# A change to a kernel

A Trainium2 kernel in raw Bass. Each change is traced through the code before it is run; then its result is given, and at the end why.

## The inputs

From the reference program:

~~~python
kernel_name = 'mk_perceiver_d2_seqx_r2_e4c3b0'
~~~

The reference program's inputs, by name, type and shape:

~~~text
x: float32 [1, 512, 512]
ctx_1024: float32 [1, 8192, 512]
mask_BxS2_bk0: bool [1, 8192]
mask_Bx1xSxS2_ik1: int32 [1, 1, 512, 8192]
L0_xattn_Wq: float32 [512, 512]
L0_xattn_bq: float32 [512]
L0_xattn_Wkv: float32 [1024, 512]
L0_xattn_bkv: float32 [1024]
L0_xattn_qn_w: float32 [32]
L0_xattn_qn_b: float32 [32]
L0_xattn_kn_w: float32 [32]
L0_xattn_kn_b: float32 [32]
L0_xattn_Wo: float32 [512, 512]
L0_xattn_bo: float32 [512]
L0_attn_w_qkv: float32 [512, 1536]
L0_attn_b_qkv: float32 [1536]
L0_attn_w_out: float32 [512, 512]
L0_attn_b_out: float32 [512]
L0_ffn_router: float32 [512, 8]
L0_ffn_W1: float32 [8, 512, 2048]
L0_ffn_W2: float32 [8, 2048, 512]
L1_xattn_Wq: float32 [512, 512]
L1_xattn_bq: float32 [512]
L1_xattn_Wk: float32 [512, 512]
L1_xattn_bk: float32 [512]
L1_xattn_Wv: float32 [512, 512]
L1_xattn_bv: float32 [512]
L1_xattn_Wo: float32 [512, 512]
L1_xattn_bo: float32 [512]
L1_attn_cantor_coords: float32 [1024]
L1_attn_Wq: float32 [512, 512]
L1_attn_Wk: float32 [512, 512]
L1_attn_Wv: float32 [512, 512]
L1_attn_Wo: float32 [512, 512]
L1_attn_bo: float32 [512]
L1_ffn_Wg: float32 [512, 8]
L1_ffn_W1: float32 [8, 512, 1024]
L1_ffn_W2: float32 [8, 1024, 512]
~~~

## The kernel

This version passes the check below. Parts that the changes do not touch are left out, as marked.

~~~python
import numpy as np
import concourse.bass as bass
from concourse import mybir
F32 = mybir.dt.float32
F32R = mybir.dt.float32r
BF16 = mybir.dt.bfloat16
I32 = mybir.dt.int32
U8 = mybir.dt.uint8
U32 = mybir.dt.uint32
ALU = mybir.AluOpType
ACT = mybir.ActivationFunctionType
AX = mybir.AxisListType
S, D, H, HD = 512, 512, 16, 32
SK, KT, NT = 8192, 128, 64
CHT = 4
# ... lines 16 to 24 left out
class Queue:
    def __init__(self, name):
        self.name, self.items, self.stack = name, [], []
    def __call__(self, fn, tok=None, n=1):
        self.items.append(("op", fn, tok, n))
    def take(self, tok, n=1):
        assert tok.to == self.name, (tok.name, tok.to, self.name)
        self.items.append(("take", tok, n))
# ... lines 33 to 35 left out
    def give(self, tok, n=1):
        self.items.append(("give", tok, n))
    def load(self, reg, src, lo, hi):
        self.items.append(("load", reg, src, lo, hi))
    def begin(self, kind, *what):
        self.stack.append((self.items, kind, what))
        self.items = []
    def end(self):
        body = self.items
        self.items, kind, what = self.stack.pop()
# ... lines 46 to 48 left out
    def _run(self, e, items, R):
        for it in items:
            if it[0] == "op":
                ins = it[1](e, R)
                if it[2] is not None:
# ... lines 54 to 60 left out
            elif it[0] == "load":
# ... lines 62 to 69 left out
def constants():
    p = np.arange(128)
    f = np.float32
    parts = {}
    parts["ident"] = np.eye(128, dtype=f)
    parts["identb"] = parts["ident"]
    c = np.arange(128)
    bs = np.zeros((128, 4, 128), f)
    bk = np.zeros((128, 4, 128), f)
# ... lines 79 to 88 stand in the diff
        og[:, g, 8 * g:8 * g + 8] = 1
    parts["og"] = og.reshape(128, 128)
    parts["up"] = (p[:, None] < c[None]).astype(f)
    parts["upb"] = parts["up"]
    parts["onesb"] = np.ones((128, 128), f)
    parts["tri"] = np.broadcast_to((np.arange(8)[:, None] > np.arange(8)[None]).astype(f).reshape(1, 64), (128, 64))
    parts["e8"] = np.broadcast_to(np.arange(8, dtype=f) * 8, (128, 8))
    parts["e4"] = np.broadcast_to(np.arange(8, dtype=f) * 4, (128, 8))
    parts["thr"] = np.broadcast_to(np.array(NV[:-1], f), (128, len(NV) - 1))
    parts["iota"] = np.broadcast_to(np.arange(72, dtype=f), (128, 72))
    parts["tm"] = (p[:, None] - NT).astype(f)
    parts["cq"] = np.where(c[None] < p[:, None], f(-BIG), f(0))
    parts["ck"] = np.where(p[:, None] < c[None], f(-BIG), f(0))
    r = np.arange(384)[None] - 128 - p[:, None]
    parts["bandq"] = np.where((r >= -32) & (r <= 31), f(0), f(-BIG))
    parts["bandk"] = np.where((r >= -31) & (r <= 32), f(0), f(-BIG))
    parts["z12"] = np.zeros((128, 12), f)
    parts["one"] = np.ones((128, 1), f)
    parts["e5"] = np.full((128, 1), 1e-5, f)
    parts["e6"] = np.full((128, 1), 1e-6, f)
    off, at = {}, 0
    for k, v in parts.items():
        off[k] = (at, v.shape[1])
        at += v.shape[1]
    return np.concatenate(list(parts.values()), 1), off
def build(nc, a, out, stop=99, dbg=None):
    q = {n: Queue(n) for n in ("pe", "act", "dve", "pool", "sp")}
    pe, act, dve, pool, sp = (q[n] for n in ("pe", "act", "dve", "pool", "sp"))
    toks = {}
    def T(name, to):
        if name not in toks:
            toks[name] = Tok(nc, name, to)
        assert toks[name].to == to, name
        return toks[name]
    base = (nc.sbuf_base + 31) // 32 * 32
    def sb(name, shape, dt, at):
        size = int(np.prod(shape[1:])) * {F32: 4, F32R: 4, I32: 4, BF16: 2, U8: 1}[dt]
        assert at % 32 == 0 and base + at + size <= nc.sbuf_usable_end, (name, at, size)
        return nc.alloc_sbuf_tensor_at(name, shape, dt, offset=base + at)
# ... lines 128 to 134 stand in the diff
    QST, KST, VT, RAW, CH, CL = 0, 32768, 65536, 73728, 81920, 90112
    PP, RR, AO, WK, WV, HL = 98304, 114688, 122880, 131072, 147456, 163840
    KC, SQ, STD, RSH, CON = 176128, 184320, 192512, 194560, 196608
    qst = sb("qst", [128, H, 512], F32R, QST)
    kst = sb("kst", [128, H, 512], F32R, KST)
    vt = sb("vt", [128, CHT, 512], F32, VT)
    raw = sb("raw", [128, CHT, 4, KT], F32, RAW)
    ch = sb("ch", [128, CHT, 4, KT], F32R, CH)
    cl = sb("cl", [128, CHT, 4, KT], F32R, CL)
# ... lines 144 to 146 left out
    wkh = sb("wkh", [128, 4, 512], F32R, WK)
    wkl = sb("wkl", [128, 4, 512], F32R, WK + 8192)
    wvh = sb("wvh", [128, 4, 512], F32R, WV)
    wvl = sb("wvl", [128, 4, 512], F32R, WV + 8192)
    hl = sb("hl", [128, 2, 3, 512], F32R, HL)
    kc = sb("kc", [128, 4, 512], F32, KC)
    sq = sb("sq", [128, 4, 512], F32, SQ)
    std = sb("std", [128, 512], F32, STD)
    rsl = sb("rsl", [128, 512], F32R, STD)
    rsh = sb("rsh", [128, 512], F32R, RSH)
# ... lines 157 to 169 left out
    chr_ = sb("chr", [128, 4, 512], F32, CH)
    wr1 = sb("wr1", [128, 4, 512], F32, KST)
    wr2 = sb("wr2", [128, 4, 512], F32, KST + 8192)
    rawf = raw[:].rearrange("p k c t -> p k (c t)")
    C = {}
    at = CON
    for k, dt in KEEP.items():
        C[k] = sb("c_" + k, [128, COFF[k][1]], dt, at)
# ... lines 178 to 180 left out
    def sm(name, n, dt=F32, parts=128):
        nonlocal at
        if name not in small:
            small[name] = sb(name, [parts, n], dt, at)
            at += (n * 4 + 31) // 32 * 32
        return small[name]
    mrow = nc.dram_tensor("mrow", (67, KT), F32).ap()
    ends = nc.dram_tensor("ends_in", (2, S), F32).ap()
    fr = {b: T("fr%d" % b, "pe") for b in range(8)}
    def load(dst, src, tok):
        sp(lambda e, R: e.dma_start(dst, src), tok, 16)
    load(cst[:], a["consts"], T("ld_c", "dve"))
    m32 = sm("m32", 32, I32)[0:NT, :]
    m8 = m32.bitcast(U8)
    load(m32, a["mask0"], T("ld_m", "dve"))
    bcol = sm("bcol", 32)
    load(bcol[:, 0:28], a["cols0"], T("ld_b", "dve"))
    bcol1 = sm("bcol1", 12)
    load(bcol1[:], a["cols1"], T("ld_b", "dve"))
    load(xs[:], a["x"], T("ld_x", "dve"))
    load(wk0[:], a["L0_xattn_WkT"], T("ld_k0", "dve"))
    load(wq0[:], a["L0_xattn_WqT"], T("ld_q0", "dve"))
    dve.take(T("ld_c", "dve"), 16)
    for k in KEEP:
        o, w = COFF[k]
        dve(lambda e, R, k=k, o=o, w=w: e.tensor_copy(C[k][:], cst[:, o:o + w]), T("con", "dve"))
    dve.take(T("con", "dve"), len(KEEP))
    for t in fr.values():
# ... lines 209 to 213 left out
    lst = sm("lst", NLIST + 4, I32)
    some = sm("some", 1)
    dchain = T("dchain", "dve")
    def chain(fn, tok=dchain):
# ... lines 218 to 223 stand in the diff
        chain(lambda e, R: e.tensor_scalar(neg[0:NT, :], keep, 1.0, BIG, ALU.subtract, ALU.mult), T("neg", "sp"))
        sp.take(T("neg", "sp"))
        sp(lambda e, R: e.dma_start(mrow[0:NT, :], neg[0:NT, :]), T("mrow", "sp"), 16)
# ... lines 227 to 230 left out
        pe(lambda e, R: e.matmul(ps[0:NT, 7, 0:1], C["up"][0:NT, 0:NT], act64, start=True, stop=True), T("pe_dve", "dve"))
        dve.take(T("pe_dve", "dve"))
        chain(lambda e, R: e.tensor_copy(rank[0:NT, :], ps[0:NT, 7, 0:1]))
        chain(lambda e, R: e.tensor_scalar(o64[0:NT, :], C["iota"][0:NT, 0:NLIST], rank[0:NT, :], act64, ALU.is_equal, ALU.mult),
              T("dve_pe", "pe"))
        pe.take(T("dve_pe", "pe"))
        pe(lambda e, R: e.matmul(ps[0:1, 7, 0:NLIST], C["tm"][0:NT, :], o64[0:NT, :], start=True, stop=True))
        pe(lambda e, R: e.matmul(ps[0:1, 7, 128:128 + NLIST], C["one"][0:NT, :], o64[0:NT, :], start=True, stop=True), T("pe_dve", "dve"))
# ... lines 239 to 244 left out
        dve(lambda e, R: e.tensor_scalar(lst[0:1, NLIST:NLIST + 1], occ[0:1, 0:1], 1.0, 1.0, ALU.max, ALU.subtract), dchain)
# ... lines 246 to 249 left out
    def load_all(reg, src, hi):
        for n in ("pe", "act", "dve", "pool", "sp"):
            q[n].take(T("l_n_" + n, n))
            q[n].load(reg, lambda R: src, 0, hi)
# ... lines 254 to 256 left out
    keep0, act0 = sm("keep0", 128), sm("act0", 1)
# ... lines 258 to 260 left out
    load(mrow[NT:NT + 3, :], a["mrows"], T("mrow2", "sp"))
    load(ends, a["ends"], T("mrow2", "sp"))
    sp.take(T("mrow2", "sp"), 32)
    make_list(keep0[0:NT, :], act0[0:NT, :])
    eps5, eps6 = C["e5"], C["e6"]
    def flat(w):
        return w[:].rearrange("p k c t -> p k (c t)")
    def split(src, hi, lo, ready, n, tok):
        if ready is not None:
            act.take(ready, n)
        act(lambda e, R: e.activation(hi, src, ACT.Copy), T("w_hi", "dve"))
        dve.take(T("w_hi", "dve"))
        dve(lambda e, R: e.tensor_tensor(lo, src, hi.bitcast(F32), ALU.subtract), tok)
# ... lines 274 to 279 left out
    def layernorm(x, y, yh, yl, banks):
        st, mv, sd, rs = sm("ln_st", 24), sm("ln_mv", 8), sm("ln_sd", 4), sm("ln_rs", 4)
# ... lines 282 to 293 left out
        for t in range(4):
# ... lines 295 to 297 left out
            for c in range(4):
                pe(lambda e, R, t=t, c=c, b=b: e.transpose(ps[:, b, 128 * c:128 * c + 128], y[:, t, 128 * c:128 * c + 128], C["ident"][:]),
# ... lines 300 to 302 left out
            act(lambda e, R, t=t, v=v: e.activation(yh[:, :, 128 * t:128 * t + 128], v, ACT.Copy), T("ln_rdy", "pe") if yl is None else T("ln_h", "dve"))
            if yl is not None:
                dve.take(T("ln_h", "dve"))
                dve(lambda e, R, t=t, v=v: e.tensor_tensor(yl[:, :, 128 * t:128 * t + 128], v, yh[:, :, 128 * t:128 * t + 128].bitcast(F32), ALU.subtract),
# ... lines 307 to 311 left out
    def product(o, wh, wl, xh, xl, tok, part=None):
        n = len(wh)
        ops = [(c, k) for c in range(n) for k in range(3)]
        half = len(ops) // 2
        for c, k in ops if part is None else ops[part * half:(part + 1) * half]:
            w, x = ((wh[c], xh[c]), (wl[c], xh[c]), (wh[c], xl[c]))[k]
            first, last = (c, k) == ops[0], (c, k) == ops[-1]
            pe(lambda e, R, w=w, x=x, first=first, last=last: e.matmul(o, w, x, start=first, stop=last), tok if last else None)
    class Heads:
        def __init__(self, wh, wl, xh, xl, bias, norm, dst, is_q, mask=False):
            self.wh, self.wl, self.xh, self.xl, self.bias, self.norm, self.dst, self.mask = wh, wl, xh, xl, bias, norm, dst, mask
            self.dup, self.lo = (1, 2) if is_q else (2, 1)
            self.gate = None if is_q else T("kq_free", "sp")
            self.done = T("qst_rdy" if is_q else "kst_rdy", "pe")
        def project(self, g, b, part=None):
            if part in (None, 0):
                pe.take(fr[b])
            product(ps[:, b, :], [self.wh[:, c, 128 * g:128 * g + 128] for c in range(4)], [self.wl[:, c, 128 * g:128 * g + 128] for c in range(4)],
                    self.xh, self.xl, T("hp_ps", "act"), part)
            if part == 0:
                return
            bias = self.bias[:, g:g + 1]
            act.take(T("hp_ps", "act"))
            if self.norm:
                if g == 0:
                    act.take(T("kc_free", "act"))
                act(lambda e, R: e.activation(sq[:, g, :], ps[:, b, :], ACT.Square, bias=bias), T("hp_sq", "pe"))
                act(lambda e, R: e.activation(kc[:, g, :], ps[:, b, :], ACT.Identity, bias=bias), fr[b])
            else:
                s = g % 2
                act.take(T("hl_free", "act"))
                act(lambda e, R: e.activation(hl[:, s, self.dup, :], ps[:, b, :], ACT.Identity, bias=bias), T("hp_dup", "sp"))
                act(lambda e, R: e.activation(hl[:, s, 0, :], ps[:, b, :], ACT.Identity, bias=bias), T("hp_hi", "dve"))
                dve.take(T("hp_hi", "dve"))
                chain(lambda e, R: e.scalar_tensor_tensor(out=hl[:, s, self.lo, :], in0=ps[:, b, :], scalar=bias,
                                                          in1=hl[:, s, 0, :].bitcast(F32), op0=ALU.add, op1=ALU.subtract))
# ... lines 348 to 392 stand in the diff
                sp.give(T("kc_free", "act"))
            if self.gate:
                sp.take(self.gate)
            for j in range(4):
                sp(lambda e, R, j=j: e.dma_start(self.dst[0:96, 4 * g + j, :].bitcast(F32), hl[32 * j:32 * j + 32, s, :, :].bitcast(F32)), d, 16)
            if self.mask:
# ... lines 399 to 407 stand in the diff
    xctx = a["ctxT"]
    mk1 = kst[104:105, 0, :]
    def idx(i, k):
        return lambda R: lst[0:1, bass.ds(i(R) * CHT + k, 1)]
    def load_chunk(i):
        sp.take(T("raw_free", "sp"))
        for k in range(CHT):
            sp.load("c%d" % k, idx(i, k), 0, NT)
# ... lines 416 to 421 stand in the diff
        sp.take(T("mk", "sp"), 16 * CHT)
    def split_chunk(k):
# ... lines 424 to 431 stand in the diff
        pe.take(T("c_rdy", "pe"))
        pe.give(T("raw_free", "sp"))
    def values(k, b, part=None):
        if part in (None, 0):
            pe.take(fr[b])
        product(ps[:, b, :], [ch[:, k, c, :] for c in range(4)], [cl[:, k, c, :] for c in range(4)],
                [wvh[:, c, :] for c in range(4)], [wvl[:, c, :] for c in range(4)], T("v_ps", "act"), part)
    def values_out(k, b):
        act.take(T("v_ps", "act"))
        act.take(T("vt_free", "act"))
        act(lambda e, R: e.activation(vt[:, k, :], ps[:, b, :], ACT.Copy), fr[b])
    def largest(rows):
        mx = sm("mx", 64)
# ... lines 445 to 458 left out
    def shift_rows(row):
        mx = sm("mx", 64)
# ... lines 461 to 463 left out
        for t in range(4):
            pe(lambda e, R, t=t: e.transpose(ps[0:H, 4, 128 * t:128 * t + 128], mx[:, 16 * t:16 * t + 16], C["ident"][:]),
               T("mx_t", "act") if t == 3 else None)
        act.take(T("mx_t", "act"))
        act(lambda e, R: e.activation(mh[0:H, :], ps[0:H, 4, :], ACT.Copy, scale=-1.0), T("mx_h", "dve"))
        dve.take(T("mx_h", "dve"))
        chain(lambda e, R: e.scalar_tensor_tensor(out=ml[0:H, :], in0=ps[0:H, 4, :], scalar=-1.0, in1=mh[0:H, :].bitcast(F32),
                                                  op0=ALU.mult, op1=ALU.subtract))
# ... lines 472 to 475 left out
        sp(lambda e, R: e.dma_start(qst[row + 1:row + 2, :, :].bitcast(F32), ml[0:H, :].bitcast(F32)), T("sh", "sp"), 16)
        sp.take(T("sh", "sp"), 32)
        sp.give(T("sh_rdy", "pe"))
# ... lines 479 to 485 stand in the diff
            if t == 0 and u == 0:
                pe.take(T("kst_rdy", "pe"))
            pe.take(fr[u])
            if s:
                pe.give(T("p_rdy", "dve"))
            pe(lambda e, R: e.matmul(ps[:, u, :], kst[0:99, h, KT * t:KT * t + KT], qst[0:99, h, :], start=True, stop=mask is None),
               T("qk", "act") if mask is None else None)
            if mask is not None:
                pe(lambda e, R: e.matmul(ps[:, u, :], C["identb"][:], mask[:, t, :], start=False, stop=True), T("qk", "act"))
# ... lines 495 to 497 left out
            if t != 3:
                act.take(T("pa_free", "act"))
            act(lambda e, R: e.activation(pp[:, 4 * (s % 2) + u, :], ps[:, u, :], ACT.Exp, scale=SCALE), fr[u])
        def pv(s):
# ... lines 502 to 504 left out
            for j in range(4):
                tok = T("s_ps", "dve") if t == 3 else T("vt_free", "act") if g == 3 else None
                pe(lambda e, R, j=j: e.matmul(ps[32 * j:32 * j + 32, 4 + g % 2, :], vt[:, t, 128 * g + 32 * j:128 * g + 32 * j + 32],
                                              pp[:, 4 * (s % 2) + j, :], start=(t == 0), stop=(t == 3), skip_group_check=True), tok if j == 3 else None)
        def adds(s):
# ... lines 510 to 512 left out
            for u in range(4):
                x = pp[:, 4 * (s % 2) + u, :]
                dve.take(T("p_rdy", "dve"))
                if t == 1:
                    y = pp[:, 4 * (1 - s % 2) + u, :]
# ... lines 518 to 526 stand in the diff
            dve.take(T("s_ps", "dve"))
# ... lines 528 to 546 stand in the diff
        pv(15)
        for u in range(4):
# ... lines 549 to 555 stand in the diff
            pe(lambda e, R, j=j: e.matmul(ps[32 * j:32 * j + 32, 6, :], C["og"][:, 32 * g:32 * g + 32], rr[:, j, :], start=False, stop=False,
                                          skip_group_check=True), T("rr_free", "dve") if j == 3 else None)
    sm_mh, sm_ml = (sb(n, [H, 512], F32R, HL + o) for n, o in (("mh", 0), ("ml", 2048)))
    zb = sm("zb", 256)[:].bitcast(BF16)
    bcc = sm("bcc", 8)
# ... lines 561 to 566 left out
    for k in range(4):
        pool(lambda e, R, k=k: e.dma_start(xrows[1024 + 64 * k:1088 + 64 * k, :].rearrange("p (b n) -> (p b) n", b=2), zb.bitcast(F32)), T("zr", "pool"), 16)
    def xattn(L):
# ... lines 570 to 575 stand in the diff
            dve.give(T("kq_free", "sp"), 4)
            dve.give(T("vt_free", "act"), 4)
            dve.take(T("ld_b", "dve"), 32)
# ... lines 579 to 583 left out
            chain(lambda e, R: e.tensor_tensor(bcc[:], bcol[:, 0:8], ps[:, 7, 0:8], ALU.subtract))
# ... lines 585 to 587 left out
            bias, bv = bcc, bcol[:, 8:12]
            qn, kn = (bcol[:, 12:13], bcol[:, 13:14]), (bcol[:, 14:15], bcol[:, 15:16])
        else:
            sp.take(T("xs_rdy", "sp"))
            sp(lambda e, R: e.dma_start(xsave, xs[:].rearrange("p t n -> p (t n)")), T("xsave", "sp"), 16)
            for w, n, d in ((wq0, "q", "act"), (wk0, "k", "act")):
                load(w[:], a[p + "W%sT" % n], T("ld_%s1" % n, d))
            sp.take(T("xsave", "sp"), 16)
# ... lines 596 to 601 stand in the diff
        load(wv0[:], a[p + "WvT"], T("ld_w", "act"))
        for w, ld, h, l, n in ((wq0, "ld_q0", wqh, wql, "wq_rdy"), (wk0, "ld_k0", wkh, wkl, "wk_rdy")):
            if L == 0:
                dve.take(T(ld, "dve"), 16)
                center_weight(w[:])
                dve.give(T("dve_act", "act"))
                split(w[:], h[:], l[:], T("dve_act", "act"), 1, T(n, "pe"))
            else:
# ... lines 610 to 615 stand in the diff
        if L == 0:
            sp.take(T("x_free", "sp"))
        row_of(qst[96:97], 66, 1)
        sp.take(T("q1", "sp"), 16)
        hq = Heads(wqh, wql, [yth[:, c, :] for c in range(4)], [ytl[:, c, :] for c in range(4)], bias[:, 0:4], qn, qst, True)
        hk = chunk_heads(bias[:, 4:8], kn)
        B = (7, 4, 5, 7)
        for g in range(4):
            hq.project(g, B[g])
        act.give(T("kst_ok", "sp"))
        hq.stack()
        if qn:
            hq.variance(4)
        pe.take(T("wv_rdy", "pe"))
        chunk_taken()
        values(0, 7)
        values_out(0, 7)
        values(1, 4)
        values_out(1, 4)
# ... lines 635 to 640 stand in the diff
        hk.stack()
        for g in range(4):
            hk.project(g, (5, 0, 1, 5)[g])
        if kn:
# ... lines 645 to 658 stand in the diff
        pe.take(T("qst_rdy", "pe"), 4)
        pe.take(T("kst_rdy", "pe"), 4)
        largest(97)
# ... lines 662 to 671 left out
        pe.take(T("sh_rdy", "pe"))
        pe.give(T("kst_rdy", "pe"), 4)
        for n in q:
# ... lines 675 to 713 stand in the diff
        general(L, hk, kn)
        dve.give(T("x_free", "sp"))
        sp.take(T("kq_free", "sp"), 4)
        sp.give(T("kq_free", "sp"), 4)
        load(wr1[:], a["L%d_attn_Wk" % L], T("ld_wk", "act"))
        load(wr2[:], a["L%d_attn_Wv" % L], T("ld_wv", "act"))
        sp.take(T("x_free", "sp"))
        load(xs[:].rearrange("p t n -> p (t n)"), a["x"].rearrange("p t n -> p (t n)") if L == 0 else xsave, T("ld_xb", "dve"))
        load(bo[:], a[p + "bo"].broadcast_to([128, 512]), T("ld_xb", "dve"))
        finish(bv, wkh, wkl, 2)
        pe.give(T("raw_free", "sp"))
    cnt, uni = sm("cnt", 64), sm("uni", 1)
# ... lines 726 to 746 left out
    def seen_keys():
        kt, k64, a64, u = sm("kt", 64), sm("keep0", 128), sm("act0", 1), sm("un", 64)
# ... lines 749 to 767 left out
        dve(lambda e, R: e.tensor_tensor(rsl[:], std[:], rsh[:].bitcast(F32), ALU.subtract), T("hp_rs", "pe"))
    mneg = sb("mneg", [128, CHT, 512], BF16, CL)
    rawi = sb("rawi", [128, CHT, 512], I32, RAW)
    bad = sm("bad", 1, I32)
    def judge(L):
        okc = sm("okc", 2)
        chain(lambda e, R: e.tensor_scalar(sq[:, 0, :], ps[:, 6, :], 1e25, None, ALU.is_le, ALU.add, accum_out=okc[:, 0:1]))
        if L == 1:
            chain(lambda e, R: e.tensor_tensor(okc[:, 0:1], okc[:, 0:1], uni[:], ALU.mult))
# ... lines 777 to 779 left out
        pe(lambda e, R: e.matmul(ps[0:1, 7, 0:1], okc[:, 0:1], C["one"][:], start=True, stop=True), T("pe_dve", "dve"))
        invert_sums()
        dve.take(T("pe_dve", "dve"))
        chain(lambda e, R: e.tensor_tensor(okc[0:1, 1:2], some[0:1, :], ps[0:1, 7, 0:1], ALU.mult))
# ... lines 784 to 787 left out
    def general(L, hk, kn):
# ... lines 789 to 791 left out
        pe.take(T("hp_rs", "pe"))
        pe.take(T("wo_rdy", "pe"))
        pe.take(T("wq_rdy", "pe"))
        pe.give(T("raw_free", "sp"))
        sp.take(T("raw_free", "sp"))
        load(rawf, a[p + "WkT"], T("g_w", "dve"))
        load(chr_[:], a[p + "WvT"], T("ld_w", "act"))
        dve.take(T("g_w", "dve"), 16)
        if L == 0:
            center_weight(rawf)
        dve.give(T("dve_act", "act"))
        split(rawf, wkh[:], wkl[:], T("dve_act", "act"), 1, T("wk_rdy", "pe"))
        split(chr_[:], wvh[:], wvl[:], T("ld_w", "act"), 16, T("wv_rdy", "pe"))
        pe.take(T("wk_rdy", "pe"))
        pe.take(T("wv_rdy", "pe"))
        pe.give(T("raw_free", "sp"))
        if L == 1:
            dve(lambda e, R: e.tensor_copy(lst[0:1, 0:NT], C["iota"][0:1, 0:NT]), dchain)
            dve(lambda e, R: e.memset(lst[0:1, NLIST + 1:NLIST + 2], NT // CHT), dchain)
            dve.take(dchain, 2)
            sp(lambda e, R: e.dma_start(mrow[0:NT, :], mrow[NT + 1:NT + 2, :].broadcast_to([NT, KT])), T("mrow", "sp"), 16)
# ... lines 813 to 818 stand in the diff
        def chunk(with_values):
            load_chunk(lambda R: R["i"])
# ... lines 821 to 826 stand in the diff
                hk.project(g, 7)
            if kn:
# ... lines 829 to 834 stand in the diff
                    values_out(k, (7, 4)[k % 2])
            for b in (4, 7):
                pe.take(fr[b])
                pe.give(fr[b])
            pe.give(T("raw_free", "sp"))
            if L == 1:
                sp.take(T("raw_free", "sp"))
                sp(lambda e, R: e.dma_start(rawi[:], a["mkeys"][bass.ds(R["i"] * CHT, CHT)].rearrange("k p n -> p k n")), T("g_w", "dve"), 16)
                dve.take(T("g_w", "dve"), 16)
                dve(lambda e, R: e.tensor_scalar(mneg[:], rawi[:], 1, -BIG, ALU.is_equal, ALU.mult), T("dve_pe", "pe"))
                pe.take(T("dve_pe", "pe"))
                pe.give(T("raw_free", "sp"))
# ... lines 847 to 850 left out
        for h in range(H):
            for t in range(4):
                b = t
                pe.take(fr[b])
                pe(lambda e, R, h=h, t=t, b=b: e.matmul(ps[:, b, :], qst[0:97, h, 128 * t:128 * t + 128], kst[0:97, h, :], start=True, stop=L == 0,
                                                                   skip_group_check=L == 1),
                   T("mx_ps", "dve") if L == 0 else None)
                if L == 1:
                    for k in range(CHT):
                        pe(lambda e, R, k=k, t=t, b=b: e.matmul(ps[:, b, KT * k:KT * k + KT], mneg[:, k, 128 * t:128 * t + 128], C["identb"][:],
                                                                start=False, stop=True, skip_group_check=True), T("mx_ps", "dve") if k == CHT - 1 else None)
# ... lines 862 to 871 left out
        if L == 1:
# ... lines 873 to 878 left out
            for h in range(H):
                dve(lambda e, R, h=h: e.tensor_tensor(qst[0:96, h, :], qst[0:96, h, :].bitcast(F32), al_[0:96, :], ALU.mult), dchain)
# ... lines 881 to 888 left out
            dve.begin("if", lambda R: R["ng"] == 0)
            chain(lambda e, R: e.memset(ao[:], float("nan")))
            dve.end()
# ... lines 892 to 898 stand in the diff
        dve.take(T("rr_free", "dve"))
        invert_sums()
        sp.take(T("raw_free", "sp"))
        load(rawf, a[p + "WoT"], T("ld_w", "act"))
        load(chr_[:], a["L%d_attn_Wq" % L], T("ld_wq", "act"))
        split(rawf, wkh[:], wkl[:], T("ld_w", "act"), 16, T("wo_rdy", "pe"))
        split(chr_[:], wvh[:], wvl[:], T("ld_wq", "act"), 16, T("wq_rdy", "pe"))
        for n in q:
            q[n].end()
    def finish(bv, woh, wol, loads):
        ah, al = ([w[:, g].rearrange("p c t -> p (c t)") for g in range(4)] for w in (ch, cl))
        pe.take(T("hp_rs", "pe"))
        for g in range(4):
            b = g
            pe.take(fr[b])
            pe(lambda e, R, g=g, b=b: e.matmul(ps[:, b, :], C["bs"][:, 128 * g:128 * g + 128], rsh[:], start=True, stop=False))
            pe(lambda e, R, g=g, b=b: e.matmul(ps[:, b, :], C["bs"][:, 128 * g:128 * g + 128], rsl[:], start=False, stop=True), T("hp_rb", "dve"))
            dve.take(T("hp_rb", "dve"))
            t = sq[:, g, :]
            chain(lambda e, R, g=g, b=b, t=t: e.tensor_tensor(t, ao[:, g, :], ps[:, b, :], ALU.mult))
# ... lines 919 to 921 left out
            act(lambda e, R, g=g, t=t: e.activation(ah[g], t, ACT.Identity, bias=bv[:, g:g + 1]), T("at_h", "dve"))
            dve.take(T("at_h", "dve"))
            dve(lambda e, R, g=g, t=t: e.scalar_tensor_tensor(out=al[g], in0=t, scalar=bv[:, g:g + 1], in1=ah[g].bitcast(F32), op0=ALU.add, op1=ALU.subtract),
# ... lines 925 to 929 left out
        pe.take(T("wo_rdy", "pe"))
# ... lines 931 to 939 left out
    def sattn(L):
        yh, yl = ([w[:, c, :] for c in range(4)] for w in (yth1, ytl1))
        layernorm(xs, y1, yth1, ytl1, (4, 5, 6, 7))
        if L == 0:
            bias = bcol[:, 16:28]
            keys_of = lambda t: (128 * t, 512 - 128 * t)
            queries_of = lambda t: (0, 128 * t + 128)
            out_q = lambda t, w: (0, 128, C["cq"][:])
            out_k = lambda t, w: (w - 128, 128, C["ck"][:])
            order, ns = (3, 2, 1, 0), 96
        else:
            bias = C["z12"][:]
            keys_of = queries_of = lambda t: (min(max(128 * t - 64, 0), 256), 256)
            band = lambda n: lambda t, w: (0, 256, C[n][:, 128 + keys_of(t)[0] - 128 * t:384 + keys_of(t)[0] - 128 * t])
# ... lines 954 to 956 left out
        pe.take(T("wq_rdy", "pe"))
        hq = Heads(wvh, wvl, yh, yl, bias[:, 0:4], None, qst, True)
        hk = Heads(wkh, wkl, yh, yl, bias[:, 4:8], None, kst, False)
        split(wr1[:], wkh[:], wkl[:], T("ld_wk", "act"), 16, T("wk_rdy", "pe"))
        split(wr2[:], flat(ch), flat(cl), T("ld_wv", "act"), 16, T("wv_rdy", "pe"))
        for g in range(4):
            hq.project(g, (0, 1, 2, 3)[g])
        hq.stack()
        pe.take(T("wk_rdy", "pe"))
        pe.take(T("wv_rdy", "pe"))
        pe.give(T("kst_ok", "sp"))
        sp.take(T("raw_free", "sp"))
        load(rawf, a["L%d_attn_Wo" % L], T("ld_w", "act"))
        sp.take(T("kst_ok", "sp"))
        row_of(kst[ns:ns + 2], 66, 2)
        if L == 1:
            often = std[0:2, :]
            load(often, a["often"], T("ld_of", "act"))
            split(often, rsh[0:2, :], rsl[0:2, :], T("ld_of", "act"), 16, T("of_rdy", "pe"))
# ... lines 976 to 978 left out
            for k in range(2):
                for n, w in ((0, rsh), (1, rsl)):
# ... lines 981 to 985 left out
        for t in range(4):
            b = (7, 4, 7, 4)[t]
            pe.take(fr[b])
            product(ps[:, b, :], [x[:, 128 * t:128 * t + 128] for x in yh], [x[:, 128 * t:128 * t + 128] for x in yl],
                    [flat(ch)[:, c, :] for c in range(4)], [flat(cl)[:, c, :] for c in range(4)], T("v_ps", "act"))
            values_out(t, b)
# ... lines 992 to 997 stand in the diff
        pe.take(T("kst_rdy", "pe"), 4)
        mx = sm("mx", 64)
        v = mx[:].rearrange("p (t h) -> p h t", h=H)
        n = 0
        for h in range(H):
            for t in range(4):
# ... lines 1004 to 1008 left out
                pe(lambda e, R, h=h, t=t, b=b, k0=k0, w=w: e.matmul(ps[:, b, 0:w], qst[0:ns, h, 128 * t:128 * t + 128], kst[0:ns, h, k0:k0 + w],
                                                                   start=True, stop=False, skip_group_check=True))
                pe(lambda e, R, b=b, o=o, ow=ow, m=m: e.matmul(ps[:, b, o:o + ow], C["identb"][:], m, start=False, stop=True, skip_group_check=True),
# ... lines 1012 to 1024 left out
        def pv(s):
# ... lines 1026 to 1028 left out
            first, last = s % 4 == 0, s % 4 == 3
            if first:
                pe.take(fr[b])
                if L == 1:
                    pe(lambda e, R: e.matmul(ps[:, b, :], zb[:, 0:128], zb, start=True, stop=False, skip_group_check=True))
            for j in range(4):
                pe(lambda e, R, j=j: e.matmul(ps[32 * j:32 * j + 32, b, q0:q0 + w], vt[:, t, 128 * g + 32 * j:128 * g + 32 * j + 32],
                                              pp[:, 4 * (s % 2) + j, 0:w], start=first and L == 0, stop=last, skip_group_check=True))
            for j in range(4):
                pe(lambda e, R, j=j: e.matmul(ps[32 * j:32 * j + 32, 6, q0:q0 + w], C["og"][:, 32 * g:32 * g + 32], pp[:, 4 * (s % 2) + j, 0:w],
                                              start=False, stop=False, skip_group_check=True), T("s_ps", "dve") if last and j == 3 else None)
# ... lines 1040 to 1084 left out
    def route(L):
# ... lines 1086 to 1155 left out
        first, tx = rs("first", 8), rs("tx", 64)
# ... lines 1157 to 1238 left out
    def moe(L):
# ... lines 1240 to 1299 left out
        def item(N):
# ... lines 1301 to 1325 left out
            for f in range(FT):
# ... lines 1327 to 1333 left out
                for d in range(4):
                    last = d == 3 and f % 4 == 3
# ... lines 1336 to 1423 left out
def arrange(I):
# ... lines 1425 to 1460 left out
    for L, r in ((0, "router"), (1, "Wg")):
# ... lines 1462 to 1469 left out
    A["cols0"] = c(np.concatenate([col(f["L0_xattn_bq"]), col(bkv[:512]), col(bkv[512:])]
                                  + [np.tile(f["L0_xattn_" + n], 4)[:, None] for n in ("qn_w", "qn_b", "kn_w", "kn_b")]
# ... lines 1472 to 1483 left out
~~~

## The check

Each version is built for the chip and then run in the instruction-level simulator with its race detector on. The run must end, and the outputs must be finite and agree with the reference within bounds. A version can fail by a data race, a semaphore race, a deadlock, NaN or inf, wrong values, a read of memory that it has not written, or a refusal by the build. The simulator fills memory that was never written with NaN and refuses most reads of bytes that still belong to an earlier tile. The race detector takes semaphore waits and drains, with what follows from them, as order. Queue order serves between TensorE's matmuls and transposes, except in the row-tile case below; on another engine it does not order a compute instruction's write after an earlier compute instruction's read, whatever the distance. It also counts as data races, when nothing orders them, two engines on one PSUM bank and 32-partition quadrant, reads included; two matmuls from different row tiles of one tiling mode into one bank and quadrant; and two Pool instructions in which different Q7 cores both read or both write the same 16 partitions, the cores being counted from each operand's start partition. A wait on an engine's compute instruction covers its earlier compute instructions. Most reads of SBUF or PSUM bytes last written under another tensor's name are refused, padding included.

## Change 1, to the kernel above

~~~diff
--- before.py
+++ after.py
@@ -79,10 +79,10 @@
     for g in range(4):
         for j in range(4):
             bs[32 * j + 8 * g, g, 32 * j:32 * j + 32] = 1
-            bk[32 * g + 8 * j, g, 32 * j:32 * j + 32] = 1
+            bk[4 * g + j::32, g, 32 * j:32 * j + 32] = 1
     parts["bs"] = bs.reshape(128, 512)
     parts["bk"] = bk.reshape(128, 512)
-    parts["blk32"] = ((p[:, None] // 32) == (np.arange(32)[None] // 8)).astype(f) / f(32)
+    parts["blk4"] = ((p[:, None] // 32) == (np.arange(44)[None] - 12)).astype(f) / f(32)
     parts["blkb"] = ((p[:, None] // 32) == (c[None] // 32)).astype(f) / f(32)
     og = np.zeros((128, 4, 32), f)
     for g in range(4):
@@ -128,7 +128,7 @@
     ps = nc.alloc_psum_tensor("ps", [128, 8, 512], F32)
     _, COFF = constants()
     CW = sum(w for _, w in COFF.values())
-    KEEP = {"ident": F32, "bs": F32R, "bk": F32R, "blk32": F32, "og": F32, "up": F32,
+    KEEP = {"ident": F32, "bs": F32R, "bk": F32R, "blk4": F32, "og": F32, "up": F32,
             "upb": BF16, "onesb": BF16, "tri": F32, "e8": F32, "e4": F32, "thr": F32,
             "bandq": BF16, "bandk": BF16, "z12": F32,
             "iota": F32, "tm": F32, "cq": BF16, "ck": BF16, "identb": BF16, "one": F32, "e5": F32, "e6": F32}
@@ -218,6 +218,12 @@
         dve(fn, tok)
         if tok is dchain:
             dve.take(dchain)
+    achain = T("achain", "act")
+    dev = sm("dev", 128)
+    hot = sm("hot", 1)
+    def want_exp():
+        act(lambda e, R: e.activation(hot[:], C["one"][:], ACT.Exp), achain)
+        act.take(achain)
     def make_list(keep, act64):
         neg = sm("neg", 128)
         rank, occ, o64 = sm("rank", 1), sm("occ", NLIST), sm("o64", NLIST)
@@ -348,45 +354,59 @@
                 dve.give(T("hp_lo", "sp"))
                 dve.give(fr[b])
         def variance(self, b):
+            self.deviation(b)
+            self.invert()
+        def deviation(self, b):
             pe.take(T("hp_sq", "pe"), 4)
             pe.take(fr[b])
             for g in range(4):
-                pe(lambda e, R, g=g: e.matmul(ps[32 * g:32 * g + 32, b, :], C["blk32"][:], sq[:, g, :], start=True, stop=True),
-                   T("hp_var", "act") if g == 3 else None)
+                for t in range(4):
+                    pe(lambda e, R, g=g, t=t: e.matmul(ps[32 * t:32 * t + 32, b, 0:128], C["blk4"][:, 12 - 4 * g:44 - 4 * g], sq[:, g, 128 * t:128 * t + 128],
+                                                       start=g == 0, stop=g == 3, skip_group_check=True), T("hp_var", "act") if g == 3 and t == 3 else None)
             act.take(T("hp_var", "act"))
-            act(lambda e, R: e.activation(std[:], ps[:, b, :], ACT.Sqrt, bias=eps6[:, 0:1]), T("hp_std", "dve"))
+            act(lambda e, R: e.activation(dev[:], ps[:, b, 0:128], ACT.Sqrt, bias=eps6[:, 0:1]), achain)
+            act.take(achain)
+            act.give(fr[b])
+            act.give(T("hp_std", "dve"))
+            want_exp()
+        def invert(self):
             dve.take(T("hp_std", "dve"))
-            dve.give(fr[b])
-            chain(lambda e, R: e.reciprocal(std[:], std[:]))
-            chain(lambda e, R: e.tensor_copy(rsh[:], std[:]))
-            dve(lambda e, R: e.tensor_tensor(rsl[:], std[:], rsh[:].bitcast(F32), ALU.subtract), T("hp_rs", "pe"))
+            chain(lambda e, R: e.reciprocal(dev[:], dev[:]))
+            for t in range(4):
+                dve(lambda e, R, t=t: e.tensor_copy(rsh[32 * t:32 * t + 32, 128 * t:128 * t + 128], dev[32 * t:32 * t + 32, :]), dchain)
+            dve.take(dchain, 4)
+            for t in range(4):
+                dve(lambda e, R, t=t: e.tensor_tensor(rsl[32 * t:32 * t + 32, 128 * t:128 * t + 128], dev[32 * t:32 * t + 32, :],
+                                                      rsh[32 * t:32 * t + 32, 128 * t:128 * t + 128].bitcast(F32), ALU.subtract),
+                    T("hp_rs", "pe") if t == 3 else None)
         def scale(self, g, b):
-            w, bb = self.norm
             if g == 0:
                 pe.take(T("hp_rs", "pe"))
             pe.take(fr[b])
             pe(lambda e, R: e.matmul(ps[:, b, :], C["bk"][:, 128 * g:128 * g + 128], rsh[:], start=True, stop=False))
             pe(lambda e, R: e.matmul(ps[:, b, :], C["bk"][:, 128 * g:128 * g + 128], rsl[:], start=False, stop=True), T("hp_rb", "dve"))
+        def scaled(self, g, b):
+            x = kc[:, g, :]
             dve.take(T("hp_rb", "dve"))
-            x, s = kc[:, g, :], g % 2
-            chain(lambda e, R: e.tensor_tensor(x, x, ps[:, b, :], ALU.mult))
+            chain(lambda e, R: e.scalar_tensor_tensor(out=x, in0=x, scalar=self.norm[0], in1=ps[:, b, :], op0=ALU.mult, op1=ALU.mult))
             dve.give(fr[b])
-            dve(lambda e, R: e.tensor_scalar(x, x, w, bb, ALU.mult, ALU.add), T("hp_t", "act"))
+            dve.give(T("hp_t", "act"))
+        def parts(self, g):
+            x, s, bb = kc[:, g, :], g % 2, self.norm[1]
             act.take(T("hp_t", "act"))
             act.take(T("hl_free", "act"))
-            act(lambda e, R: e.activation(hl[:, s, 0, :], x, ACT.Copy), T("hp_hi", "dve"))
-            act(lambda e, R: e.activation(hl[:, s, self.dup, :], x, ACT.Copy), T("hp_dup", "sp"))
+            act(lambda e, R: e.activation(hl[:, s, 0, :], x, ACT.Identity, bias=bb), T("hp_hi", "dve"))
+            act(lambda e, R: e.activation(hl[:, s, self.dup, :], x, ACT.Identity, bias=bb), T("hp_dup", "sp"))
             dve.take(T("hp_hi", "dve"))
-            dve(lambda e, R: e.tensor_tensor(hl[:, s, self.lo, :], x, hl[:, s, 0, :].bitcast(F32), ALU.subtract), T("hp_lo", "sp"))
-        def stack(self, ahead=1):
-            for g in range(4 + ahead):
-                if g < 4:
-                    self.stack_out(g)
-                if g >= ahead:
-                    self.stack_wait(g - ahead)
+            dve(lambda e, R: e.scalar_tensor_tensor(out=hl[:, s, self.lo, :], in0=x, scalar=bb, in1=hl[:, s, 0, :].bitcast(F32),
+                                                    op0=ALU.add, op1=ALU.subtract), T("hp_lo", "sp"))
+        def stack(self):
+            for g in range(4):
+                self.stack_out(g)
+                self.stack_wait(g)
         def stack_out(self, g):
             s = g % 2
-            d = T("st%d" % s, "sp")
+            d = T("st%d" % s, "pool")
             sp.take(T("hp_dup", "sp"))
             sp.take(T("hp_lo", "sp"))
             if self.norm and g == 3:
@@ -399,9 +419,11 @@
                 sp(lambda e, R: e.dma_start(self.dst[96:97, 4 * g:4 * g + 4, :].bitcast(F32),
                                             mk1.rearrange("a (b t) -> a b t", b=1).bitcast(F32).broadcast_to([1, 4, 512])), d, 16)
         def stack_wait(self, g):
-            sp.take(T("st%d" % (g % 2), "sp"), 80 if self.mask else 64)
-            sp.give(self.done)
-            sp.give(T("hl_free", "act"))
+            pool.take(T("st%d" % (g % 2), "pool"), 80 if self.mask else 64)
+            pool.give(self.done)
+            pool.give(T("hl_free", "act"))
+            if self.mask and g == 3:
+                pool.give(T("mk_free", "sp"))
     def row_of(dst, i, rows):
         sp(lambda e, R: e.dma_start(dst.rearrange("p h (b t) -> p (h b) t", t=KT).bitcast(F32),
                                     mrow[i:i + 1, :].rearrange("a (b t) -> a b t", b=1).broadcast_to([rows, 4 * H, KT])), T("q1", "sp"), 16)
@@ -416,6 +438,7 @@
             sp(lambda e, R, k=k: e.dma_start(raw[:, k, :, :].rearrange("p c t -> p (c t)"),
                                              xctx[bass.ds(R["c%d" % k], 1)].rearrange("a p n -> (a p) n")), T("ld_ctx", "act"), 16)
     def load_mask(i):
+        sp.take(T("mk_free", "sp"))
         for k in range(CHT):
             sp.load("m%d" % k, idx(i, k), 0, NT)
             sp(lambda e, R, k=k: e.dma_start(mk1[:, KT * k:KT * k + KT].bitcast(F32), mrow[bass.ds(R["m%d" % k], 1), :]), T("mk", "sp"), 16)
@@ -424,8 +447,13 @@
         if k == 0:
             act.take(T("ld_ctx", "act"), 16 * CHT)
         act(lambda e, R: e.activation(ch[:, k], raw[:, k], ACT.Copy), T("c_hi", "dve"))
+    def split_chunk_low(k):
         dve.take(T("c_hi", "dve"))
         dve(lambda e, R: e.tensor_tensor(cl[:, k], raw[:, k], ch[:, k].bitcast(F32), ALU.subtract), T("c_rdy", "pe") if k == CHT - 1 else None)
+    def zero_rs():
+        for w in (rsh, rsl):
+            dve(lambda e, R, w=w: e.memset(w[:].bitcast(F32), 0.0), dchain)
+        dve.take(dchain, 2)
     def chunk_heads(bias, norm):
         return Heads(wkh, wkl, [ch[:, :, c, :] for c in range(4)], [cl[:, :, c, :] for c in range(4)], bias, norm, kst, False, True)
     def chunk_taken():
@@ -479,7 +507,7 @@
     def zero_sums():
         pe.take(fr[6])
         pe(lambda e, R: e.matmul(ps[:, 6, :], zb[:, 0:128], zb, start=True, stop=False, skip_group_check=True))
-    def attend(during, mask=None):
+    def attend(before, after, mask=None):
         def qk(s, u):
             g, t = s // 4, s % 4
             h = 4 * g + u
@@ -518,9 +546,12 @@
                     dve(lambda e, R, u=u, x=x, y=y: e.tensor_tensor(rr[:, u, :], x, y, ALU.add), T("pa_free", "act"))
                 elif t:
                     dve(lambda e, R, u=u, x=x: e.tensor_tensor(rr[:, u, :], rr[:, u, :], x, ALU.add), T("pa", "dve"))
+                    if u:
+                        dve.take(T("pa", "dve"))
+                        dve.give(T("pa_free", "act"))
             if t >= 2:
-                dve.take(T("pa", "dve"), 4)
-                dve.give(T("pa_free", "act"), 4)
+                dve.take(T("pa", "dve"))
+                dve.give(T("pa_free", "act"))
                 if t == 3:
                     dve.give(T("r_rdy", "pe"))
         def group_done(g):
@@ -528,19 +559,25 @@
             if g == 3:
                 dve.give(T("vt_free", "act"))
             dve(lambda e, R: e.tensor_tensor(ao[:, g, :], ao[:, g, :], ps[:, 4 + g % 2, :], ALU.add), fr[4 + g % 2])
-        pe.take(fr[7])
-        pe.give(fr[7])
+        want_exp()
         for s in range(16):
             for u in range(4):
                 qk(s, u)
-            if s % 4 == 1:
-                sums((s // 4 - 1) % 4)
+            before(s)
+            if s in (1, 4):
+                b = {1: 7, 4: 5}[s]
+                pe.take(fr[b])
+                pe.give(fr[b])
+            if s == 13:
+                sums(2)
             if s:
                 pv(s - 1)
-                if s % 4 == 0:
-                    group_done(s // 4 - 1)
+                if s in (1, 5, 9):
+                    sums((s // 4 - 1) % 4)
                 adds(s - 1)
-            during(s)
+            if s in (4, 8, 12):
+                group_done(s // 4 - 1)
+            after(s)
         for u in range(4):
             pe.take(fr[u])
             pe.give(T("p_rdy", "dve"))
@@ -549,7 +586,7 @@
             pe.give(fr[u])
         group_done(3)
         adds(15)
-        during(16)
+        after(16)
     def sums(g):
         pe.take(T("r_rdy", "pe"))
         for j in range(4):
@@ -570,6 +607,7 @@
         p = "L%d_xattn_" % L
         if L == 0:
             act.give(T("raw_free", "sp"))
+            act.give(T("mk_free", "sp"))
             dve.give(T("kc_free", "act"))
             dve.give(T("pa_free", "act"), 8)
             dve.give(T("hl_free", "act"), 2)
@@ -596,6 +634,8 @@
             sp.give(T("xs_free", "dve"))
             seen_keys()
             bias, bv, qn, kn = bcol1, bcol1[:, 8:12], None, None
+        if kn:
+            zero_rs()
         layernorm(xs, y0, yth, ytl, (4, 5, 6, 7))
         load_all("nl", lst[0:1, NLIST:NLIST + 1], 15)
         load_chunk(lambda R: 0)
@@ -610,6 +650,7 @@
                 split(w[:], h[:], l[:], T("ld_" + n[1] + "1", "act"), 16, T(n, "pe"))
         for k in range(CHT):
             split_chunk(k)
+            split_chunk_low(k)
         split(wv0[:], wvh[:], wvl[:], T("ld_w", "act"), 16, T("wv_rdy", "pe"))
         ln_take((4, 5, 6, 7))
         pe.take(T("wq_rdy", "pe"))
@@ -635,6 +676,8 @@
         if qn:
             for g in range(4):
                 hq.scale(g, (2, 3)[g % 2])
+                hq.scaled(g, (2, 3)[g % 2])
+                hq.parts(g)
         pe.take(T("wk_rdy", "pe"))
         sp.take(T("kst_ok", "sp"))
         load_mask(lambda R: 0)
@@ -645,14 +688,15 @@
             hk.variance(0)
         values(2, 7)
         values_out(2, 7)
-        values(3, 4)
-        values_out(3, 4)
         if kn:
             for g in range(4):
                 hk.scale(g, (2, 3)[g % 2])
+                hk.scaled(g, (2, 3)[g % 2])
+                hk.parts(g)
         load_chunk(lambda R: 1)
-        for k in range(CHT):
+        for k in range(CHT - 1):
             split_chunk(k)
+            split_chunk_low(k)
         row_of(kst[97:99], 66, 2)
         sp.take(T("q1", "sp"), 16)
         sp.give(T("ones_rdy", "pe"))
@@ -675,39 +719,68 @@
             q[n].begin("loop", "nl", "i")
         load_chunk(lambda R: R["i"] + 2)
         load_mask(lambda R: R["i"] + 1)
-        hk.stack(1 if kn else 0)
-        half = {s: (s // 2, s % 2) for s in range(8)} if kn else {0: (0, 0), 1: (0, 1), 2: (1, 0), 3: (1, 1), 5: (2, 0), 6: (2, 1), 9: (3, 0), 10: (3, 1)}
-        def during(s):
+        hk.stack()
+        if kn:
+            keys = {2: (0,), 3: (1,), 4: (2,), 5: (3,), 6: (4, 5), 7: (6, 7)}
+            rbs, vals = {10: 0, 11: 1, 12: 2, 13: 3}, {11: (0,), 12: (1,)}
+        else:
+            keys = {2: (0,), 3: (1,), 4: (2,), 5: (3,), 6: (4,), 7: (5,), 9: (6,), 10: (7,)}
+            rbs, vals = {}, {11: (0,), 12: (1,)}
+        vals.update({13: (2,), 14: (3,), 15: (4, 5)})
+        VB = (7, 4, 7, 5)
+        def before(s):
             if s == 0:
+                values(3, VB[3])
+            if s == 2:
                 chunk_taken()
-            if s in half:
-                hk.project(half[s][0], 7, half[s][1])
-            if kn:
-                if s == 8:
-                    hk.variance(7)
-                if s in (10, 11):
-                    for k, b in enumerate((5, 7)):
-                        hk.scale(2 * (s - 10) + k, b)
-            if 13 <= s:
-                k = s - 13
-                values_out(k, (7, 4)[k % 2])
+            for k in keys.get(s, ()):
+                hk.project(k // 2, 7, k % 2)
+            if kn and s == 8:
+                hk.deviation(7)
+            for k in vals.get(s, ()):
+                values(k // 2, VB[k // 2], k % 2)
+            if s in rbs:
+                hk.scale(rbs[s], 5)
+        def after(s):
+            if s in rbs:
+                hk.scaled(rbs[s], 5)
+            if kn and s == 8:
+                hk.invert()
+            if s - 1 in rbs:
+                hk.parts(rbs[s - 1])
+            last = {1: 3, 15: 0, 16: 1}.get(s)
+            if last is not None:
+                split_chunk_low(last)
+            k = {14: 0, 15: 1, 16: 2, 0: 3}.get(s)
+            if k is not None:
+                values_out(k, VB[k])
                 split_chunk(k)
-            if 12 <= s < 16:
-                values(s - 12, (7, 4)[s % 2])
-        attend(during)
+            if s == 16:
+                split_chunk_low(2)
+        attend(before, after)
         for n in q:
             q[n].end()
-        pe.take(T("c_rdy", "pe"))
-        pe.give(T("raw_free", "sp"))
-        sp.take(T("raw_free", "sp"))
-        load(rawf, a[p + "WoT"], T("ld_w", "act"))
-        load(chr_[:], a["L%d_attn_Wq" % L], T("ld_wq", "act"))
+        def first(s):
+            if s == 0:
+                values(3, VB[3])
+            if s == 2:
+                chunk_taken()
+                sp.take(T("raw_free", "sp"))
+                load(rawf, a[p + "WoT"], T("ld_w", "act"))
+                load(chr_[:], a["L%d_attn_Wq" % L], T("ld_wq", "act"))
         def rest(s):
-            if s == 4:
-                split(rawf, wkh[:], wkl[:], T("ld_w", "act"), 16, T("wo_rdy", "pe"))
-            if s == 8:
-                split(chr_[:], wvh[:], wvl[:], T("ld_wq", "act"), 16, T("wq_rdy", "pe"))
-        attend(rest)
+            if s == 0:
+                values_out(3, VB[3])
+                split_chunk(3)
+            if s == 1:
+                split_chunk_low(3)
+            if 5 <= s <= 8:
+                k = s - 5
+                split(rawf[:, k], wkh[:, k], wkl[:, k], T("ld_w", "act") if k == 0 else None, 16, T("wo_rdy", "pe") if k == 3 else None)
+            if 10 <= s <= 13:
+                k = s - 10
+                split(chr_[:, k], wvh[:, k], wvl[:, k], T("ld_wq", "act") if k == 0 else None, 16, T("wq_rdy", "pe") if k == 3 else None)
+        attend(first, rest)
         sums(3)
         dve.take(T("rr_free", "dve"))
         judge(L)
@@ -813,6 +886,8 @@
             sp.take(T("mrow", "sp"), 16)
         tell_all()
         load_all("ng", lst[0:1, NLIST + 1:NLIST + 2], 16)
+        if kn:
+            zero_rs()
         mx, mc = sm("mx", 64), sm("mc", 4)
         v = mx[:].rearrange("p (t h) -> p h t", h=H)
         chain(lambda e, R: e.memset(mx[:], -2 * BIG))
@@ -821,6 +896,7 @@
             load_mask(lambda R: R["i"])
             for k in range(CHT):
                 split_chunk(k)
+                split_chunk_low(k)
             pe.take(T("c_rdy", "pe"))
             hk.stack()
             for g in range(4):
@@ -829,6 +905,8 @@
                 hk.variance(7)
                 for g in range(4):
                     hk.scale(g, 7)
+                    hk.scaled(g, 7)
+                    hk.parts(g)
             if with_values:
                 for k in range(CHT):
                     values(k, (7, 4)[k % 2])
@@ -892,7 +970,7 @@
         for n in q:
             q[n].begin("loop", "ng", "i")
         chunk(True)
-        attend(lambda s: None, mneg if L == 1 else None)
+        attend(lambda s: None, lambda s: None, mneg if L == 1 else None)
         for n in q:
             q[n].end()
         sums(3)
@@ -992,6 +1070,8 @@
         for g in range(4):
             hk.project(g, (0, 1, 2, 3)[g])
         hk.stack()
+        pool.give(T("bo_free", "sp"))
+        sp.take(T("bo_free", "sp"))
         load(bo[:], a["L%d_attn_bo" % L].broadcast_to([128, 512]), T("ld_xb", "dve"))
         split(rawf, wkh[:], wkl[:], T("ld_w", "act"), 16, T("wo_rdy", "pe"))
         pe.take(T("qst_rdy", "pe"), 4)
~~~

### Trace

1. Hunks in order.
- `bk` and `blk32`→`blk4` (44 columns): constants and the KEEP name.
- `achain`, `dev` [128,128], `hot` [128,1], `want_exp`: new small tiles and a ScalarE self-semaphore.
- `variance` splits into `deviation`/`invert`; `scale` into `scale`/`scaled`/`parts`: `sq`, `dev`, `rsh`, `rsl`, `kc`, `hl`.
- `stack_wait` moves from sp to pool; new `mk_free`.
- `split_chunk_low`, `zero_rs`.
- `attend(before, after)`: order of `sums`, `group_done`, `pa_free`, takes of fr7/fr5.
- xattn prologue: `values(3)` and the split of k=3 move into the loop. New `keys`, `rbs`, `vals`, `VB`.
- Final attend: weight loads and splits in pieces.
- general: `zero_rs`, two lambdas. sattn: `bo_free`.

2. Variance values. `blk4[p,n]` is 1/32 where `p//32 == n-12`. For g=0 the slice is 12:44, so column m is hot for p//32=m. For g=3 it is 0:32, hot for m=12..15. So output partition 32t+4g+j holds head 4g+j for columns 128t..128t+127. `start=g == 0` opens each of four quadrants once, and g=1..3 accumulate. The Trainium skill's PSUM page clears has_written per bank and written quadrant, so t=1 does not disturb t=0. Rows m=16..31 get zero, then sqrt(eps), which is finite. M=32 fills every quadrant, so `ps[:, b, 0:128]` is fully written.

3. Does `bk` read the right rows? `bk[4 * g + j::32, ...]` sums rows 4g+j+32t over t, so the three off-diagonal blocks of `rsh`/`rsl` must be zero. `zero_rs` memsets both under their own names and takes `dchain` twice. `invert` then writes only the diagonal blocks. `invert_sums` fills all of `rsh`/`rsl`, but general calls `zero_rs` afterwards, before its chunks, and L=1 has no norm. `rsl` shares bytes with `std`, which the norm path no longer writes. `center_weight`, the `layernorm` middle and `largest` are partly left out; no printed line there writes `std`.

4. Overwrites in `invert`. `dev` is rewritten by the next Sqrt, which follows `hp_sq`, `kc_free`, and sp's take of `hp_lo` for g=3, issued by VectorE after the earlier reads of `dev`. `rsh` was last read by `scale(3)`, whose `hp_rb` VectorE has taken. Slices start in matching quadrants for both inputs. `act.take(achain)` precedes `act.give(fr[b])`, so the bank is released after the read completes.

5. `scaled` and `parts`. (x·w)·r is stored, then Identity with bias bb and (x+bb)−hi: the same value as before. `scalar_tensor_tensor` has one PSUM input. `chain` completes before `fr[b]` and `hp_t` are given. The split closes arithmetically and in order.

6. Stack on pool. For g=2, slot 0, sp issues only after `hp_dup`, after ScalarE's `hl_free`, which pool gives after `st0` reached 64 (80 with mask). Two groups therefore never share the semaphore in flight. What did sp's own wait protect? `mk1`: the next `load_mask` takes `mk_free`, given by pool at g==3. Counts: one initial give, then one take and one give per chunk in prologue, loop and general. `bo` in sattn: `bo_free` follows the last `stack_wait`. `bo` and `wr1` in xattn come after attention has taken `kst_rdy`, through `x_free` and `kq_free`. `mh`/`ml` over `hl` follow PE's takes of `qst_rdy` and `kst_rdy`. No exposed overwrite is left on the printed lines.

7. `pa_free`. For t=1 the four ops give 4. For t=2,3, u=1..3 each take one `pa` and give one, then the tail takes and gives one: 4. Takes by exp are 4 for each t≠3. Twelve against twelve per group. Each give trails the completed add of the previous u.

8. `vt_free` and `vt`. Four initial: the prologue takes 3, trip 0's `after(0)` takes the fourth. Gives come from pv(12), pv(13), pv(14) at s=13,14,15, and `group_done(3)`. Takes for k=0,1,2 fall at `after(14)`, `after(15)`, `after(16)`, and k=3 at the next `after(0)`. Does PE read vt3 before it is written? pv(3) is at s=4, after `pe.take(fr[5])`, which `values_out(3,5)` gave. vt0..2 are covered at s=1 by fr7 from `values_out(2,7)`, the last of the three on ScalarE.

9. Chunk buffers. `split_chunk(0)` at `after(14)` writes `ch[:,0]` after `v_ps` of `values(0)` (s=11,12), which covers the projections too. k=1 follows values at s=13,14; k=2 follows s=15; k=3 follows the next s=0. Low halves run at 15, 16, 16 and 1, each after its `c_hi`. `c_rdy` comes from k=3 and `chunk_taken` at s=2 takes it. `load_chunk(i+2)` waits for that `raw_free` on sp, while s=0,1 use the earlier stacked keys, so no cycle forms. In the final attend `chr` is loaded over `ch` after the same `raw_free`: `values(3)` is covered through `values_out(3)`, `c_hi` and `c_rdy`.

10. Banks with kn. Bank 7: projections s=2..7, deviation s=8, values 0 at s=11, values 2 at s=15 after `values_out(0)` gives fr7. Bank 4: `group_done(2)` at s=12, values 1 at s=13. Bank 5: `group_done(1)` at s=8, `scale` at s=10..13, then pv(12) at s=13. Can pv(12) block for ever? It needs fr5 from `scaled(3)`, queued in `after(13)` behind `adds(12)`. `adds(12)` needs only `p_rdy`, which qk(13) gave before pv(12), and `parts(2)` comes after `scaled(3)`. So VectorE reaches it. `sums(2)` precedes pv(12) and uses `r_rdy` from `adds(11)`. At s=0, `values(3,5)` uses fr5 from `group_done(3)`.

11. L=1 schedule: projections end at s=10 in bank 7, values start at s=11 after VectorE gives fr7. `hl_free` for g=2 and g=3 at s=7 and s=10 needs stack 0 and 1, whose gate's giving line is left out; the groups' queries end at s=3 and s=7.

12. Split in quarters: `rawf[:, k]` and `wkh[:, k]` are both [128,512]; the load is taken at k=0, the token sits on k=3, and `ready is not None` handles the others. general's attend finds fr7 and fr5 free. The small area grows by about 600 bytes; its total cannot be formed.

13. No printed line leads to a failure. The riskiest new access is `scale` reading all of `rsh`/`rsl` when only diagonal blocks are rewritten, closed by `zero_rs` before L=0 and again in general. Next is bank 5 at s=13, closed by `scaled(3)` not depending on pv(12). The forecast is that the version passes, with left-out lines (a user of `std`, the space total) as the remaining doubt.

Verdict before the run: it passes the check (chance of passing: 77 in 100).

### Result

The version deadlocked.

~~~text
DeadlockException: Deadlock detected!
simulate(): machine quiescent with 5 timeline(s) still parked — deadlock:
  Core 0: ACT waits for DVE, DVE waits for ACT.
  The program has branches, so an instruction said to be still to come may never run.
  Core 0: ACT is stuck at I-9447 (EventSemaphore, just before kernel.py:528): pa_free (Sem134) is 0 and must be >= 1. DVE I-12664 (TensorTensor, kernel.py:546) adds 1 on each pass of its loop, and DVE is stuck in that loop at I-12773; 143 more instructions would add to it.
  Core 0: DVE is stuck at I-12773 (EventSemaphore, just before kernel.py:352): hp_hi (Sem169) is 0 and must be >= 1. ACT I-9368 (Activation, kernel.py:350) adds 1 on each pass of its loop, and ACT is stuck in that loop at I-9447; 19 more instructions would add to it.
  Core 0: PL is stuck at I-15161 (EventSemaphore): st0 (Sem159) is 0 and must be >= 80. SP I-16933 (DMACopy, kernel.py:417) adds 16 on each pass of its loop, and SP is stuck in that loop at I-16948; 45 more instructions would add to it.
  Core 0: SP is stuck at I-16948 (EventSemaphore, just before kernel.py:417): kq_free (Sem136) is 0 and must be >= 1. ACT I-9363 (EventSemaphore, just before kernel.py:528) adds 1 on each pass of its loop, and ACT is stuck in that loop at I-9447; 14 more instructions would add to it.
  Core 0: PE is stuck at I-4700 (EventSemaphore, just before kernel.py:519): fr0 (Sem100) is 0 and must be >= 1. ACT I-9318 (Activation, kernel.py:528) adds 1 on each pass of its loop, and ACT is stuck in that loop at I-9447; 111 more instructions would add to it.
~~~

## Trying a fix

ACT waits for `pa_free` at an exp, DVE for `hp_hi` in the branch of `project` without norm, so this is the L=1 loop. `pa_free` starts at 8; steps with t=0,1,2 take 4, and `adds` of t=1,2,3 gives 4. The exps of a t=2 step therefore need `adds(s-1)` of the same step. `10: (7,)` puts the second half of g=3 into `before(10)`: DVE's `hp_hi` take now precedes `adds(9)`, while ACT's `hp_hi` follows the exps of s=10. The old `during` came after `adds`. A repair must keep DVE work of `before` out of t=2 steps. Steps 8 and 9 do: exps of 9 need only `adds(7)`, issued at s=8. The other second halves, s=3,5,7, are safe; with norm `project` gives DVE nothing.

~~~diff
--- before.py
+++ after.py
@@ -725,5 +725,5 @@
             rbs, vals = {10: 0, 11: 1, 12: 2, 13: 3}, {11: (0,), 12: (1,)}
         else:
-            keys = {2: (0,), 3: (1,), 4: (2,), 5: (3,), 6: (4,), 7: (5,), 9: (6,), 10: (7,)}
+            keys = {2: (0,), 3: (1,), 4: (2,), 5: (3,), 6: (4,), 7: (5,), 8: (6,), 9: (7,)}
             rbs, vals = {}, {11: (0,), 12: (1,)}
         vals.update({13: (2,), 14: (3,), 15: (4, 5)})
~~~

Through s=9 the exps take 32 `pa_free`, and 8 initial plus six `adds` give 32, so ACT reaches `hp_hi` without `adds(8)`. Bank 7 is given back at s=7, before the new half at s=8. The new risk is `hl_free` at s=9, which needs stack 1; its gate likely opens at s=7. Token counts and space stay unchanged. Later L=1 code, not yet reached, could hide a second fault. Chance of passing: 84 in 100.

The patched version passed the check.

The pass confirms the cycle: only the `keys` entries of the version without norm changed, and the loop ended. The patch cures the fault (not run on a chip). It gives up the later place of g=3's projection, so `hl_free` has fewer steps to return by s=9; the gate at s=7 was a guess at left-out lines. `project` in `before` still queues the `hp_hi` take ahead of `adds(s - 1)`, safe at s=3, 5, 7 and 9 by the counts alone. The try's "must" is too strict: queued behind `adds(s - 1)`, as the old `during` queued it, the half could have stayed at s=10 without this cycle.

## Why change 1 failed

In-order queues decide the case: a wait holds back everything queued behind it on its engine, however the token totals balance. The Trainium skill's PSUM page calls the ScalarE and VectorE queues strict FIFO, so a chip would hang too (not run). Before the change, every second half of `project` in the loop stood behind the `adds` of its own step, so no `hp_hi` take could hold back a credit that the exps of that step needed.

The trace in hindsight. Step 11 stopped short. It covers the L=1 schedule in a few words on bank 7 and `hl_free`, and never sets `project`'s own `hp_hi` wait against `adds`. Step 7 closed `pa_free` with "Twelve against twelve per group", a total that says nothing about where in the queue each give stands. Step 10 did order VectorE work against PE, but only "with kn", where `project` puts nothing on VectorE.

Step 1 noted `attend(before, after)`, yet no step asked which engines each call moved into `before` touches. The printed `else` branch of `project`, the takes and gives of `pa_free`, the `10: (7,)` entry and the order of `before(s)` and `adds(s - 1)` were enough to find it. Step 13's claim that no printed line leads to a failure is therefore false. Step 5's "the same value as before" holds only up to rounding, since `scaled` multiplies in another order than the old lines; that played no part here.

To carry over. When a call moves across other work in an interleaved schedule, list every engine it queues on in each branch (here norm and no norm), and check the queue position of each wait against the credits, step by step; equal totals do not exclude a cycle.
